# A change to a kernel

A Trainium2 kernel in raw Bass. Each change is traced through the code before it is run; then its result is given, and at the end why.

## The inputs

From the reference program:

~~~python
kernel_name = 'mk_decoder_preln_d4_seqx_r4_24ebf9'
~~~

The reference program's inputs, by name, type and shape:

~~~text
x: float32 [2, 1024, 256]
ctx_1024: float32 [2, 77, 256]
mask_BxS_ff1: float32 [2, 1024]
mask_BxS2_ik0: int32 [2, 77]
L0_attn_w_q: float32 [256, 256]
L0_attn_w_k: float32 [256, 256]
L0_attn_w_v: float32 [256, 256]
L0_attn_w_o: float32 [256, 256]
L0_xattn_Ws: float32 [256, 256]
L0_xattn_W: float32 [256, 256]
L0_xattn_w: float32 [256, 1]
L0_xattn_b: float32 [1, 256]
L0_xattn_Wcw: float32 [1, 256]
L0_xattn_bcw: float32 [1]
L0_xattn_Wcb: float32 [1, 256]
L0_xattn_bcb: float32 [1]
L0_ffn_Wr: float32 [256, 8]
L0_ffn_br: float32 [8]
L0_ffn_W1: float32 [8, 256, 512]
L0_ffn_b1: float32 [8, 512]
L0_ffn_W2: float32 [8, 512, 256]
L0_ffn_b2: float32 [8, 256]
L1_attn_Wk: float32 [256, 256]
L1_attn_bk: float32 [256]
L1_attn_Wq: float32 [256, 256]
L1_attn_bq: float32 [256]
L1_attn_Wv: float32 [256, 256]
L1_attn_bv: float32 [256]
L1_attn_Wp: float32 [256, 256]
L1_attn_bp: float32 [256]
L1_xattn_Wq: float32 [256, 256]
L1_xattn_Wk: float32 [256, 256]
L1_xattn_Wv: float32 [256, 256]
L1_xattn_Wcq: float32 [256, 256]
L1_xattn_Wck: float32 [256, 256]
L1_xattn_Wcv: float32 [256, 256]
L1_xattn_gamma: float32 [256]
L1_xattn_beta: float32 [256]
L1_xattn_W1: float32 [256, 256]
L1_xattn_b1: float32 [256]
L1_ffn_w1: float32 [1024, 256]
L1_ffn_b1: float32 [1024]
L1_ffn_w2: float32 [256, 1024]
L1_ffn_b2: float32 [256]
L2_attn_q_w: float32 [256, 256]
L2_attn_k_w: float32 [256, 256]
L2_attn_v_w: float32 [256, 256]
L2_attn_Wq: float32 [16, 16, 16]
L2_attn_Wk: float32 [16, 16, 16]
L2_attn_g_w: float32 [256, 256]
L2_attn_g_b: float32 [256]
L2_attn_base_decay_logits: float32 [16, 16]
L2_attn_out_w: float32 [256, 256]
L2_attn_out_b: float32 [256]
L2_attn_ln_g: float32 [256]
L2_attn_ln_b: float32 [256]
L2_xattn_Wq: float32 [256, 256]
L2_xattn_bq: float32 [256]
L2_xattn_Wk: float32 [256, 16]
L2_xattn_bk: float32 [16]
L2_xattn_Wv: float32 [256, 16]
L2_xattn_bv: float32 [16]
L2_xattn_Wo: float32 [256, 256]
L2_xattn_bo: float32 [256]
L2_ffn_W_in: float32 [2040, 256]
L2_ffn_b_in: float32 [2040]
L2_ffn_W_out: float32 [256, 2040]
L3_attn_Wq: float32 [256, 1024]
L3_attn_Wk: float32 [256, 1024]
L3_attn_Wv: float32 [256, 1024]
L3_attn_Wb: float32 [256, 8]
L3_attn_Wa: float32 [256, 8]
L3_attn_A_log: float32 [8]
L3_attn_dt_bias: float32 [8]
L3_attn_Wg: float32 [256, 1024]
L3_attn_o_norm_w: float32 [128]
L3_attn_Wo: float32 [1024, 256]
L3_attn_W_fc: float32 [256, 1024]
L3_attn_W_proj: float32 [1024, 256]
L3_xattn_Wqkv: float32 [256, 768]
L3_xattn_bqkv: float32 [768]
L3_xattn_Wqkv_aux: float32 [256, 768]
L3_xattn_bqkv_aux: float32 [768]
L3_xattn_Wo: float32 [256, 256]
L3_xattn_bo: float32 [256]
L3_xattn_g: float32 [16]
L3_ffn_router_w: float32 [8, 256]
L3_ffn_rg: float32 [8, 256, 1024]
L3_ffn_ru: float32 [8, 256, 1024]
L3_ffn_rd: float32 [8, 1024, 256]
L3_ffn_sg: float32 [256, 2048]
L3_ffn_su: float32 [256, 2048]
L3_ffn_sd: float32 [2048, 256]
~~~

## The kernel

This version passes the check below. Parts that the changes do not touch are left out, as marked.

~~~python
from contextlib import ExitStack
import numpy as np
import concourse.bass as bass
from concourse import mybir
P = 128
B = 2
S = 1024
N = B * S
NT = N // P
ST = S // P
D = 256
KC = D // P
# ... lines 13 to 20 left out
AX = mybir.AxisListType
# ... lines 22 to 27 left out
    def ps(self, name, shape, dt=F32):
# ... lines 29 to 82 left out
def norm_transpose(c, name, src, dst_tok=None, dst_T=None, eps=1e-5, gamma=None, beta=None, rms=False, ahead=(), ahead_in=None):
    nc = c.nc
    PAIRS = NT // 2
    with Stage(nc, name) as st:
# ... lines 87 to 96 left out
        with nc.Block() as block:
            @block.sync
            def _(sp):
# ... lines 100 to 104 left out
                elif ahead:
# ... lines 106 to 166 left out
def project_add(c, name, src, w, bias=None, srcT=None, gate=None):
    nc = c.nc
    PAIRS = NT // 2
    with Stage(nc, name) as st:
# ... lines 171 to 173 left out
        rest = st.sb("rest", [P, KC])
        tp = st.ps("tp", [P, 2, 512])
        out = st.ps("out", [P, 4, 512])
        s = {n: st.sem(n) for n in ("w_in", "gated", "rest", "turned", "rowT", "mult", "added")}
# ... lines 178 to 180 left out
        if gate is not None:
            loads.append((rest[:], gate))
        with nc.Block() as block:
# ... lines 184 to 216 left out
            if src is not None:
                @block.scalar
                def _(act):
                    if gate is not None:
                        act.wait_ge(s["w_in"], 16 * len(loads))
                        act.activation(rest[:], rest[:], ACT.Sigmoid, scale=-1.0).then_inc(s["rest"], 1)
                        act.wait_ge(s["rest"], 1)
                    for pr in range(PAIRS):
# ... lines 225 to 230 left out
                        for k in range(KC):
                            last = act.activation(rowT[:, pr % 2, k].rearrange("p j n -> p (j n)"), tp[:, pr % 2, k * 2 * P:(k + 1) * 2 * P],
                                                  ACT.Copy, scale=rest[:, k:k + 1])
# ... lines 234 to 250 left out
HC = 4
SLOT = 32
NC4 = H // HC
def self_attention(c, name, wqk, wv, ao, causal_after, rope, bias, bv=None):
    nc = c.nc
    kinds = wqk.shape[2]
    LH = S // 512
    nU = 2 * LH
    ROW = DH
    CD = HC * DH
    with Stage(nc, name) as st:
# ... lines 262 to 270 left out
        part = st.sb("part", [P, 3, 2, S], BF16)
        stacked = st.sb("stacked", [P, 2, HC, S], BF16)
        place16 = st.sb("place16", [P, HC * 2 * 3, SR], BF16)
        qm = st.sb("qm", [P, HC, S], BF16)
        ident16 = st.sb("ident16", [P, P], BF16)
        v = st.sb("v", [P, ST, HC, SLOT])
        ones_v = st.sb("ones_v", [P, SLOT])
        upper = st.sb("upper", [P, P])
        negmax = st.sb("negmax", [P, ST, HC, 1])
        half = st.sb("half", [P, 2, ST // 2, HC, 1])
        nm_row = st.sb("nm_row", [P, ST, HC, SR], BF16)
        pt = st.sb("pt", [P, 4, 2, 512])
        diag = st.sb("diag", [P, 4, 2, 2, P])
        oT = st.sb("oT", [P, 512])
        recip = st.sb("recip", [P, 4, HC])
# ... lines 286 to 292 stand in the diff
        NU2 = ST * 2 * LH
        MH = HC * ST // 2
        LATE = 3
# ... lines 296 to 302 stand in the diff
                    one(bi * NC4 + ci, bi, ci, False)
            one(LAST, B - 1, NC4 - 1, True)
        def sums_alone(n):
            return causal_after and n < NU2 // LH and n // 2 % ST >= ST // 2
        place = pt[:].rearrange("p a b n -> p (a b n)")[:, 0:HC * 2 * 3 * SR]
        def slot(hd):
            return slice(SLOT * hd, SLOT * hd + SLOT)
        def kind_half(u):
            return 1 - u // LH, u % LH
# ... lines 312 to 314 left out
        with nc.Block() as block:
# ... lines 316 to 332 left out
            def _(pool):
# ... lines 334 to 336 left out
                pool.memset(qm[:], 0.0)
# ... lines 338 to 348 left out
                for it in range(B * NC4):
# ... lines 350 to 355 left out
                    for u in range(nU + 2):
                        if rope is not None and u < nU:
                            pool.wait_ge(s["rot"], it * nU + (u + 1))
                            pool.tensor_tensor(unit(qk[:], u), t1[:, u % 2, :], t2[:, u % 2, :], ALU.add).then_inc(s["sum"], 1)
                        if 1 <= u <= nU:
                            pool.wait_ge(s["p1"], it * nU + u)
                            pool.tensor_tensor(unit(qk[:], u - 1), unit(qk[:], u - 1), unit(part[:, 0], u - 1),
                                               ALU.subtract).then_inc(s["rest"], 1)
                        if u >= 2:
                            pool.wait_ge(s["p2"], it * nU + (u - 1))
                            pool.tensor_tensor(unit(part[:, 2], u - 2), unit(qk[:], u - 2), unit(part[:, 1], u - 2),
                                               ALU.subtract).then_inc(s["p3"], 1)
            @block.tensor
            def _(pe):
                pe.wait_ge(s["init"], 1)
                def project(it, u):
# ... lines 372 to 375 left out
                    elif kinds == 4:
                        pe.wait_ge(s["rot"], it * nU + u)
                    elif u >= 2:
                        pe.wait_ge(s["rot"], it * nU + (u - 1))
                    for g in range(kinds // 2):
                        bank = 6 + g if kinds == 4 else 7 - u % 2
                        for k in range(KC):
                            last = pe.matmul(ps[:, bank, :], w[:, which + 2 * g, k, :],
                                             xb[:, k, h * 512:(h + 1) * 512], start=(k == 0), stop=(k == KC - 1))
# ... lines 385 to 390 stand in the diff
                            last = pe.matmul(ps[:, 4, t * CD:(t + 1) * CD], xb[:, k, t * P:(t + 1) * P],
                                             w_v[:, k, :], start=(k == 0), stop=(k == KC - 1))
                        if t == ST - 1:
                            last.then_inc(s["v_mm"], 1)
                    def maxima(m, bank):
                        hd, t = m % HC, m // HC
                        for h in range(LH):
                            last = pe.matmul(ps[:, bank + h, :], qm[:, hd, t * P:(t + 1) * P], part[:, 0, 1, h * 512:(h + 1) * 512],
                                             start=True, stop=True)
                        last.then_inc(s["mx_mm"], 1)
                    def stack(r):
                        which = 1 if r < 2 * HC else 0
                        hd, h = (r // 2, r % 2) if which else (r % HC, (r - 2 * HC) // HC)
                        if r >= 2:
                            pe.wait_ge(s["stacked"], it * NR + (r - 1))
                        out = ps[0:SR, 6 + r % 2, :]
                        for a in range(3):
                            last = pe.matmul(out, place16[:, (hd * 2 + which) * 3 + a, :], part[:, a, which, h * 512:(h + 1) * 512],
                                             start=(a == 0), stop=(a == 2), skip_group_check=True)
                        if which == 0:
                            for t in range(4):
                                last = pe.matmul(out[:, t * P:(t + 1) * P], nm_row[:, 4 * h + t, hd, :], ident16[:],
                                                 start=False, stop=True, skip_group_check=True)
                        last.then_inc(s["stack"], 1)
                    pe.wait_ge(s["p1"], it * nU + (nU - 1))
                    pe.wait_ge(s["qm"], it * LH + 1)
                    for m in range(EARLY, MH):
                        if m >= EARLY + 2:
                            pe.wait_ge(s["mx_done"], it * (MH - EARLY) + (m - EARLY - 1))
# ... lines 420 to 433 stand in the diff
                    pe.wait_ge(s["nm"], it * 2 + 1)
                    for q in range(HC):
                        stack(2 * HC + q)
                    pe.wait_ge(s["v_ready"], it + 1)
                    def scores(n):
                        qh, kt, pr = n // (2 * ST), (n // 2) % ST, n % 2
                        if n >= 2:
                            pe.wait_ge(s["ex"], it * NU2 + (n - 1))
                        if kt == 0:
                            pe.wait_ge(s["stacked"], it * NR + ((2 + qh) * HC + 2 * pr + 2))
                        if sums_alone(n):
                            t = kt - ST // 2
                            for e in range(2):
                                last = pe.matmul(ps[:, 2 * pr + e, :], stacked[0:SR, 0, 2 * pr + e, t * P:(t + 1) * P],
                                                 stacked[0:SR, 1, 2 * pr + e, S // 2:S], start=True, stop=True)
                            last.then_inc(s["sc"], 1)
                            return
                        for e in range(2):
                            last = pe.matmul(ps[:, 2 * pr + e, :], stacked[0:SR, 1, 2 * pr + e, kt * P:(kt + 1) * P],
                                             stacked[0:SR, 0, 2 * pr + e, qh * 512:(qh + 1) * 512], start=True, stop=True)
                        last.then_inc(s["sc"], 1)
                    def weigh(n):
                        qh, kt = n // (2 * ST), n // 2 % ST
                        pe.wait_ge(s["ex"], it * NU2 + (n + 2))
                        if sums_alone(n):
                            pe.sem_inc(s["pv"], 2)
# ... lines 460 to 462 left out
                        if causal_after and 0 <= j < 4:
                            pe.wait_ge(s["dg"], it * 2 * ST + (2 * kt + 2))
                        parts = []
                        for hd in range(HC):
                            u, e = n + hd // 2, hd % 2
                            src, vv = pt[:, u % 4, e, :], v[:, kt, hd, :]
# ... lines 469 to 478 left out
                        for q, four in enumerate(zip(*parts)):
                            for hd, (lhs, rhs, a, z) in enumerate(four):
                                last = pe.matmul(ps[SLOT * hd:SLOT * hd + SLOT, 4 + qh, a:z], lhs, rhs, start=(kt == 0 and q == 0),
                                                 stop=(kt == last_kt), skip_group_check=True)
                        last.then_inc(s["pv"], 2)
                    def turn(qh):
                        pe.wait_ge(s["oT_ready"], it * LH + (qh + 1))
                        for t in range(4):
                            last = pe.transpose(ps[:, 6, t * P:(t + 1) * P], oT[:, t * P:(t + 1) * P], c.ident[:])
                        last.then_inc(s["o_T"], 1)
                    def second_maxima(n):
                        pe.wait_ge(s["mx_done"], it * (2 * MH) + (MH + n))
                        maxima(MH + n, 6)
                    def half_maxima(m, h, ready):
                        hd, t = m % HC, m // HC
                        pe.matmul(ps[:, 6 + h, :], qm[:, hd, t * P:(t + 1) * P], part[:, 0, 1, h * 512:(h + 1) * 512],
                                  start=True, stop=True).then_inc(ready, 1)
                    def second_maxima(n):
                        for h in range(LH):
# ... lines 498 to 503 stand in the diff
                            pe.wait_ge(s["stacked"], it * NR + 3 * HC)
                        if n < MH:
                            second_maxima(n)
                        if n < NU2:
                            scores(n)
                            scores(n + 1)
                        if n < MH:
                            second_maxima(n + 1)
                        if n >= 2 and n != MH:
                            weigh(n - 2)
                        if n == MH - 2:
                            weigh(n)
                            pe.wait_ge(s["p3"], it * nU + nU)
                            pe.wait_ge(s["nm"], it * 2 + 2)
                            for q in range(HC):
                                stack(3 * HC + q)
                        if n == MH:
                            turn(0)
                        if not final and n in AT:
                            u = AT.index(n)
# ... lines 524 to 531 stand in the diff
            def _(act):
                def first_part(it, u):
                    act.wait_ge(s["sum"] if rope is not None else s["rot"], it * nU + (u + 1))
                    act.activation(unit(part[:, 0], u), unit(qk[:], u), ACT.Copy).then_inc(s["p1"], 1)
                def second_part(it, u):
                    act.wait_ge(s["rest"], it * nU + (u + 1))
                    act.activation(unit(part[:, 1], u), unit(qk[:], u), ACT.Copy).then_inc(s["p2"], 1)
                for u in range(nU + 1):
                    if u < nU:
# ... lines 541 to 543 left out
                def one(it, bi, ci, final):
                    def take(r):
                        which = 1 if r < 2 * HC else 0
                        hd, h = (r // 2, r % 2) if which else (r % HC, (r - 2 * HC) // HC)
                        act.wait_ge(s["stack"], it * NR + (r + 1))
                        act.activation(stacked[0:SR, which, hd, h * 512:(h + 1) * 512], ps[0:SR, 6 + r % 2, :],
                                       ACT.Copy).then_inc(s["stacked"], 1)
                    for q in range(3 * HC):
                        take(q)
                    for n in range(NU2):
                        if n == MH:
                            for q in range(HC):
                                take(3 * HC + q)
                        act.wait_ge(s["sc"], it * NU2 + (n + 1))
                        if n >= 4:
                            act.wait_ge(s["pv"], it * NU2 + (n - 3))
                        if sums_alone(n):
# ... lines 561 to 564 left out
                            last.then_inc(s["ex"], 1)
                        else:
                            act.activation(pt[:, n % 4, :, :], ps[:, 2 * (n % 2):2 * (n % 2) + 2, :], ACT.Exp,
                                           scale=DH ** -0.5).then_inc(s["ex"], 1)
                        if not final and n - 3 in AT:
                            first_part(it + 1, AT.index(n - 3))
                        if not final and n - 5 in AT:
                            second_part(it + 1, AT.index(n - 5))
                passes(act, one)
            @block.vector
            def _(dve):
# ... lines 576 to 578 left out
                def rotate(it, u):
# ... lines 580 to 582 left out
                    dve.wait_ge(s["proj"], it * nU + (u + 1))
                    if rope is not None:
                        src0, src1 = ps[:, 6, :], ps[:, 7, :]
                        if u >= 2:
                            dve.wait_ge(s["sum"], it * nU + (u - 1))
                        if which == 1:
                            dve.scalar_tensor_tensor(out=t1[:, u % 2, :], in0=src0, scalar=b[:, 1:2],
                                                     in1=cs[:, 0, h * 512:(h + 1) * 512], op0=ALU.add, op1=ALU.mult)
                        else:
                            dve.tensor_tensor(t1[:, u % 2, :], src0, cs[:, 0, h * 512:(h + 1) * 512], ALU.mult)
                        dve.tensor_tensor(t2[:, u % 2, :], src1, cs[:, 1, h * 512:(h + 1) * 512], ALU.mult).then_inc(s["rot"], 1)
                    else:
                        dve.tensor_scalar(qk[:, which, h * 512:(h + 1) * 512], ps[:, 7 - u % 2, :], b[:, which:which + 1], None,
                                          ALU.add).then_inc(s["rot"], 1)
                def single_out(it, h):
                    dve.wait_ge(s["p1"], it * nU + (nU - 1 + h))
# ... lines 599 to 608 stand in the diff
                        dve.tensor_reduce(negmax[:, m // HC, m % HC, :], ps[:, bank:bank + 2, :],
                                          AX.XY, ALU.max, negate=True).then_inc(s["mx_done"], 1)
                    def place_maxima(h):
                        nm, row = negmax[:, 4 * h:4 * h + 4], nm_row[:, 4 * h:4 * h + 4]
                        dve.drain()
                        for a in range(3):
                            last = dve.tensor_copy(row[:, :, :, SR - 3 + a:SR - 2 + a], nm)
                            if a < 2:
                                dve.drain()
                                dve.tensor_tensor(nm, nm, row[:, :, :, SR - 3 + a:SR - 2 + a], ALU.subtract)
                                dve.drain()
                        last.then_inc(s["nm"], 1)
                    def half_maximum(n):
                        for h in range(LH):
                            dve.wait_ge(s["half_mm"], it * (LH * MH) + (LH * n + h + 1))
                            dve.tensor_reduce(half[:, h, n // HC, n % HC, :], ps[:, 6 + h, :], AX.X, ALU.max,
# ... lines 625 to 630 stand in the diff
                    if bv is not None:
                        vb = bv_sb[:].rearrange("p (a h d) -> p a h d", a=1, h=HC).broadcast_to([P, ST, HC, DH])
                        dve.tensor_tensor(v[:, :, :, 0:DH], vsrc, vb, ALU.add).then_inc(s["v_ready"], 1)
                    else:
                        dve.tensor_copy(v[:, :, :, 0:DH], vsrc).then_inc(s["v_ready"], 1)
                    def finish(qh):
                        dve.wait_ge(s["pv"], it * NU2 + NU2 // LH * (qh + 1))
                        dve.tensor_copy(oT[:], ps[:, 4 + qh, :]).then_inc(s["oT_ready"], 1)
                        dve.wait_ge(s["o_T"], it * LH + (qh + 1))
# ... lines 640 to 649 left out
                        dve.tensor_tensor(dst, o[:, :, :, 0:DH], r4, ALU.mult).then_inc(s["o_done"], 1)
                    for n in range(NU2):
                        qh, kt, pr = n // (2 * ST), (n // 2) % ST, n % 2
                        j = kt - 4 * qh
                        if n < MH:
                            half_maximum(n)
                        if n == MH - 1:
                            dve.drain()
                            dve.tensor_tensor(negmax[:, ST // 2:ST], half[:, 0], half[:, 1], ALU.min)
                            place_maxima(1)
                        if causal_after and 0 <= j < 4:
                            dve.wait_ge(s["ex"], it * NU2 + (n + 1))
                            if n >= 4:
                                dve.wait_ge(s["pv"], it * NU2 + (n - 3))
                            for z, mask in enumerate((c.lower, upper)):
                                mk = mask[:].rearrange("p (a n) -> p a n", a=1).broadcast_to([P, 2, P])
                                last = dve.tensor_tensor(diag[:, n % 4, z, :, :], pt[:, n % 4, :, j * P:(j + 1) * P],
                                                         mk, ALU.mult)
                            last.then_inc(s["dg"], 1)
                        if n == NU2 // LH + 1:
                            finish(0)
                        if not final and n - 1 in AT:
                            rotate(it + 1, AT.index(n - 1))
                        if not final and n == AT[2] + 3:
# ... lines 674 to 679 stand in the diff
    for dst, src in pairs:
        sp.dma_start(dst, src).then_inc(sem, 16)
    return 16 * len(pairs)
def row_bcast(v, n, parts=P):
    return v.rearrange("(a n) -> a n", a=1).broadcast_to([parts, n])
def linear_T(c, name, srcT, jobs, width=N):
    nc = c.nc
    step = min(512, width)
    nb = width // step
    with Stage(nc, name) as st:
        ps = st.ps("ps", [P, 8, 512])
# ... lines 691 to 762 left out
def rope_T(c, name, srcT, weights, per_chunk):
    nc = c.nc
    with Stage(nc, name) as st:
        ps = st.ps("ps", [P, 8, 512])
        t12 = st.sb("t12", [P, 4, 2, 512])
        cs, sbs = weights[:2]
        proj, rot, summed = (st.sem(n, primed=n != "proj") for n in ("proj", "rot", "summed"))
# ... lines 770 to 772 left out
        with nc.Block() as block:
            @block.tensor
            def _(pe):
                with pe.Fori(0, B) as bi:
                    for i, (h, q, m) in enumerate(units):
                        pe.wait_ge(rot, bi * U + (i - 2) if i >= 4 else bi * U + 1)
# ... lines 779 to 784 left out
            def _(dve):
                with dve.Fori(0, B) as bi:
                    for i, (h, q, m) in enumerate(units):
# ... lines 788 to 797 left out
                        last.then_inc(rot, 1)
            @block.gpsimd
            def _(pool):
                with pool.Fori(0, B) as bi:
                    for i, (h, q, m) in enumerate(units):
                        pool.wait_ge(rot, bi * U + (i + 2))
                        pool.tensor_tensor(sbs[q][2][:, m, bass.ds(bi * S + h * 512, 512)], t12[:, i % 4, 0, :],
                                           t12[:, i % 4, 1, :], ALU.add).then_inc(summed, 1)
def linear_tok(c, name, srcT, w, dst=None, bias=None, resid=None, relu=False, tiles=NT, rows=P):
    nc = c.nc
    M = w.shape[1]
    with Stage(nc, name) as st:
        ps = st.ps("ps", [P, 4, 512])
# ... lines 811 to 817 left out
        with nc.Block() as block:
# ... lines 819 to 834 left out
            def _(dve):
                dve.wait_ge(w_in, total)
                for t in range(tiles):
# ... lines 838 to 852 left out
                    elif resid is not None:
# ... lines 854 to 857 left out
def additive_attention(c, name, feat, feT, txb, sw, sb_rows):
# ... lines 859 to 861 left out
    with Stage(nc, name) as st:
# ... lines 863 to 884 left out
        with nc.Block() as block:
# ... lines 886 to 919 left out
            def _(dve):
# ... lines 921 to 926 left out
                with dve.Fori(0, B) as bi:
# ... lines 928 to 938 left out
                    for q in range(2):
                        last = dve.tensor_reduce(nmax[:, q * G:(q + 1) * G], rT_ps[:, q, 0:G * S2].rearrange("p (t n) -> p t n", t=G),
                                                 AX.X, ALU.max, negate=True)
                    last.then_inc(s["nmax"], 1)
                    dve.wait_ge(s["exp"], bi + 2)
                    dve.tensor_reduce(sums[:, 0, :], e[:], AX.X, ALU.add)
# ... lines 945 to 948 left out
                    dve.tensor_reduce(sums[:, 1:3, :], es[:], AX.X, ALU.add)
# ... lines 950 to 980 left out
        ps = st.ps("ps", [P, 2, 512])
# ... lines 982 to 1003 left out
def route(c, name, srcT, w, wgt, bias=None, top=1, idx=None, wsel=None, eid=None, steps=None, empty=None, ahead=()):
    nc = c.nc
    with Stage(nc, name) as st:
# ... lines 1007 to 1009 left out
        L = st.sb("L", [P, NT, E])
# ... lines 1011 to 1028 left out
        before = st.sb("before", [P, NT, E])
# ... lines 1030 to 1041 left out
        with nc.Block() as block:
# ... lines 1043 to 1091 left out
            def _(dve):
# ... lines 1093 to 1104 left out
                def choose(i):
                    dve.tensor_reduce(m[:, i, :, 0], L[:], AX.X, ALU.max)
# ... lines 1107 to 1115 left out
                    dve.tensor_reduce(rk[:, :, 0], sel[:, i], AX.X, ALU.max)
# ... lines 1117 to 1133 left out
                if top == 1:
# ... lines 1135 to 1138 left out
                    dve.tensor_reduce(tot[:, 0, :, 0], p_[:], AX.X, ALU.add)
# ... lines 1140 to 1145 left out
                    dve.tensor_reduce(full[:], over[:], AX.X, ALU.add)
# ... lines 1147 to 1156 left out
                    dve.tensor_reduce(owner[:], past[:], AX.X, ALU.add)
# ... lines 1158 to 1164 left out
                    dve.tensor_reduce(at[:, :, 0], tmp[:], AX.X, ALU.add)
# ... lines 1166 to 1177 left out
                dve.tensor_reduce(tot[:, 0, :, 0], tmp[:], AX.X, ALU.add)
# ... lines 1179 to 1191 left out
                for i in range(2):
                    for src, dst in ((L[:], at), (wgt[:, :, 0:E], wsel)):
                        dve.tensor_tensor(tmp[:], sel[:, i], src, ALU.mult)
                        dve.drain()
                        dve.tensor_reduce(dst[:, :, i], tmp[:], AX.X, ALU.add)
                        dve.drain()
                dve.tensor_copy(idx[:], at[:])
def experts(c, name, srcT, wgt, n_experts, inner, w1, w2, gate=None, b1=None, square=False, beside=None, more=None, held=None):
# ... lines 1200 to 1203 left out
    with Stage(nc, name) as st:
# ... lines 1205 to 1208 left out
        ps = st.ps("ps", [P, 8, 512])
# ... lines 1210 to 1214 left out
        with nc.Block() as block:
# ... lines 1216 to 1263 left out
            def _(act):
                with act.Fori(0, n_experts // J) as i:
                    for u in range(UI):
                        j = u // NB
                        for m in range(MI):
# ... lines 1269 to 1275 left out
                            elif gate is None:
# ... lines 1277 to 1321 left out
        ps = st.ps("ps", [P, 8, 512])
# ... lines 1323 to 1591 left out
def softplus_attention(c, name, qT, kT, v, out):
    nc = c.nc
    units = [(b, qb, j) for b in range(B) for qb in range(S // 512) for j in range(4 * (qb + 1))]
    R = 3
    with Stage(nc, name) as st:
        la = st.sb("la", [P, R, 512])
        wt = st.sb("wt", [P, R, 512])
        ps = st.ps("ps", [P, R, 512])
        po = st.ps("po", [P, 2, 2, 512])
        s = {n: st.sem(n) for n in ("score", "abs", "log", "w", "pv", "read")}
# ... lines 1602 to 1605 left out
        with nc.Block() as block:
            @block.tensor
            def _(pe):
# ... lines 1609 to 1616 left out
                def weigh(u):
# ... lines 1618 to 1626 left out
                    last.then_inc(s["pv"], 1)
# ... lines 1628 to 1645 left out
            def _(dve):
                def copy_out(o):
                    b, qb = order[o]
                    dve.wait_ge(s["pv"], blocks[(b, qb)][-1] + 1)
                    dve.tensor_copy(out[:, b * ST + 4 * qb:b * ST + 4 * qb + 4, :].rearrange("p (g t) d -> p g (t d)", g=2),
                                    po[:, o % 2, :, :]).then_inc(s["read"], 1)
                for u, (b, qb, j) in enumerate(units):
                    dve.wait_ge(s["abs"], u + 1)
                    if u >= R:
                        dve.wait_ge(s["pv"], u - R + 1)
# ... lines 1656 to 1661 left out
                    if jj >= 0:
                        dve.drain()
                        dg = wt[:, u % R, jj * P:(jj + 1) * P]
                        last = dve.tensor_tensor(dg, dg, c.lower[:], ALU.mult)
# ... lines 1666 to 1670 left out
def softmax_attention(c, name, qT, kT, v, out, resid, causal):
    nc = c.nc
    with Stage(nc, name) as st:
        upper = st.sb("upper", [P, P])
        nm = st.sb("nm", [P, 2, 2])
# ... lines 1676 to 1678 left out
        ps = st.ps("ps", [P, 2, 2, 512])
        pTp = st.ps("pTp", [P, 2, 512])
        po = st.ps("po", [P, 2, 512])
        s = {n: st.sem(n) for n in ("mask", "score", "nmax", "exp", "turned", "copied", "pv", "out")}
# ... lines 1683 to 1685 left out
        with nc.Block() as block:
# ... lines 1687 to 1693 left out
            def _(pe):
# ... lines 1695 to 1714 left out
                def weigh(t):
# ... lines 1716 to 1724 left out
                    last.then_inc(s["pv"], 1)
# ... lines 1726 to 1733 left out
            def _(act):
                def exponent(t):
# ... lines 1736 to 1739 left out
                    act.activation(p_[:, t % 2, 0:nk], ps[:, t % 2].rearrange("p g n -> p (g n)")[:, 0:nk], ACT.Exp, scale=D ** -0.5,
                                   bias=nm[:, t % 2, 1:2], accum_out=total[:, t % 3, 0:1]).then_inc(s["exp"], 1)
                def copy(t):
                    k0, nk = keys(t)
                    act.wait_ge(s["turned"], t + 1)
                    if t >= 2:
                        act.wait_ge(s["pv"], t - 1)
# ... lines 1747 to 1756 left out
            def _(dve):
                dve.wait_ge(s["mask"], 1)
                def top(t):
# ... lines 1760 to 1762 left out
                    if causal:
                        dg = flat[:, nk - P:nk]
                        dve.tensor_tensor(dg, dg, upper[:], ALU.add)
                        dve.drain()
                    dve.tensor_reduce(nm[:, t % 2, 0:1], flat[:, 0:nk], AX.X, ALU.max, negate=True)
                    dve.drain()
                    dve.tensor_scalar(nm[:, t % 2, 1:2], nm[:, t % 2, 0:1], D ** -0.5, None, ALU.mult).then_inc(s["nmax"], 1)
                def finish(t):
# ... lines 1771 to 1773 left out
                    dve.wait_ge(s["pv"], t + 1)
# ... lines 1775 to 1798 left out
def quantize_weights(c, name, w, dst, size):
# ... lines 1800 to 1802 left out
    with Stage(nc, name) as st:
        w_sb = st.sb("w", [P, k_, M])
        part = st.sb("part", [P, 2])
        ps = st.ps("ps", [P, 8])
        w_in, summed, total = st.sem("w_in"), st.sem("summed"), st.sem("total")
        with nc.Block() as block:
# ... lines 1809 to 1813 left out
            def _(pe):
                pe.wait_ge(summed, 1)
                pe.matmul(ps[:, 0:1], c.ones[:], part[:, 0:1], start=True, stop=True).then_inc(total, 1)
            @block.vector
            def _(dve):
                dve.wait_ge(w_in, 16)
                dve.tensor_reduce(part[:, 0:1], w_sb[:], AX.XY, ALU.add, apply_absolute_value=True).then_inc(summed, 1)
# ... lines 1821 to 1823 left out
                dve.reciprocal(part[:, 1:2], size[:])
                dve.drain()
                dve.tensor_scalar(w_sb[:], w_sb[:], part[:, 1:2], -1.0, ALU.mult, ALU.max)
# ... lines 1827 to 1830 left out
def quantized_ffn(c, name, r, w1q, s1, w2q, s2, b1, b2):
# ... lines 1832 to 1834 left out
    with Stage(nc, name) as st:
# ... lines 1836 to 1847 left out
        ps = st.ps("ps", [P, 2, 2, 512])
# ... lines 1849 to 1856 left out
        with nc.Block() as block:
# ... lines 1858 to 1862 left out
            def _(dve):
                dve.tensor_copy(idb[:], c.ident[:])
                dve.tensor_reduce(am[:, 0, :], r[:], AX.X, ALU.max, apply_absolute_value=True)
# ... lines 1866 to 1886 left out
                dve.tensor_reduce(am2[:, 0, :], g[:], AX.X, ALU.max, apply_absolute_value=True)
# ... lines 1888 to 1965 left out
        ps = st.ps("ps", [P, 2, 4, 512])
# ... lines 1967 to 2070 left out
def cross_heads(c, name, qT, kT, wv, bv, outT, clip=None, gate=None):
    nc = c.nc
    HK = P // DH
    HG = HK // 2
    W = HK * S2
    WP = CROSS_CHUNKS * P
    QT = 4
    LAG = 3 if clip is None else 4
    EB = 4 if clip is None else 6
    with Stage(nc, name) as st:
# ... lines 2081 to 2088 left out
        sc = st.sb("sc", [P, 3, HK, S2])
        ex = st.sb("ex", [P, EB, WP])
# ... lines 2091 to 2093 left out
        ps = st.ps("ps", [P, 2, 2, 512])
        tp = st.ps("tp", [P, 2, 512])
        po = st.ps("po", [P, 2, 512])
        names = ("w_in", "padded", "spread", "kb", "v_mm", "v_add", "vb", "gate", "score", "read", "top", "shift", "exp", "sums", "even", "turned", "copied", "pv", "out")
# ... lines 2098 to 2108 left out
        with nc.Block() as block:
# ... lines 2110 to 2114 left out
            def _(pool):
# ... lines 2116 to 2118 left out
                pool.memset(ex[:, :, W:WP], 0.0).then_inc(s["padded"], 1)
# ... lines 2120 to 2126 left out
                def even(u):
                    pool.wait_ge(s["sums"], u + 1)
                    e = ex[:, u % EB, 0:W].rearrange("p (h n) -> p h n", h=HK)
                    r = sm[:, u % 2, :].rearrange("p (h a) -> p h a", a=1).broadcast_to([P, HK, S2])
                    pool.tensor_tensor(e, e, r, ALU.mult).then_inc(s["even"], 1)
                for u in range(U + 1):
                    if u < U and clip is not None:
                        pool.wait_ge(s["top"], u + 1)
                        m = mx[:, u % 3, :].rearrange("p (h a) -> p h a", a=1).broadcast_to([P, HK, S2])
                        pool.tensor_tensor(sc[:, u % 3], sc[:, u % 3], m, ALU.subtract).then_inc(s["shift"], 1)
# ... lines 2137 to 2142 left out
            def _(pe):
# ... lines 2144 to 2167 left out
                def turn(u):
# ... lines 2169 to 2173 left out
                    for ch in range(CROSS_CHUNKS):
                        last = pe.transpose(tp[:, ch // 4, (ch % 4) * P:(ch % 4 + 1) * P], ex[:, u % EB, ch * P:(ch + 1) * P], c.ident[:])
                    last.then_inc(s["turned"], 1)
                def weigh(g, chunks):
# ... lines 2178 to 2187 left out
                    if chunks[-1] == CROSS_CHUNKS - 1:
                        last.then_inc(s["pv"], 1)
# ... lines 2190 to 2200 left out
            def _(act):
# ... lines 2202 to 2206 left out
                def copy(u):
                    g, j = u // QT, u % QT
                    act.wait_ge(s["turned"], u + 1)
                    if g >= 2:
                        act.wait_ge(s["pv"], g - 1)
                    act.activation(eT[:, g % 2, :, j * P:(j + 1) * P], tp[:].rearrange("p a n -> p (a n)")[:, 0:WP].rearrange("p (c n) -> p c n", n=P),
                                   ACT.Copy).then_inc(s["copied"], 1)
                def bring(g):
                    q, k, _ = units[g * QT]
                    act.wait_ge(s["pv"], g + 1)
                    act.activation(outT[:, k, q * QT * P:(q + 1) * QT * P], po[:, g % 2, :], ACT.Copy,
                                   scale=1.0 if gate is None else g_sb[:, k:k + 1]).then_inc(s["out"], 1)
                for u in range(U + 2 * QT + 2):
                    if LAG <= u < U + LAG:
                        copy(u - LAG)
                    if u < U:
# ... lines 2223 to 2225 left out
                        act.activation(ex[:, u % EB, 0:W], sc[:, u % 3].rearrange("p h n -> p (h n)"), ACT.Exp,
# ... lines 2227 to 2230 left out
            def _(dve):
# ... lines 2232 to 2238 left out
                def value(i):
                    dve.wait_ge(s["v_mm"], i + 1)
                    dve.tensor_tensor(vflat[:, 2 * i:2 * i + 2, :], vslots[i].rearrange("p (e n) -> p e n", e=2),
                                      bv_sb[:].broadcast_to([P, 2, D]), ALU.add).then_inc(s["v_add"], 1)
                def top(u):
# ... lines 2244 to 2246 left out
                    o, src = sc[:, u % 3].rearrange("p (g h) n -> p g (h n)", g=2), ps[:, u % 2, :, 0:HG * S2]
                    m = mx[:, u % 3, :].rearrange("p (h a) -> p h a", a=1).broadcast_to([P, HK, S2])
                    if clip is not None:
                        dve.tensor_scalar(o, src, clip, -clip, ALU.min, ALU.max).then_inc(s["read"], 1)
                        dve.drain()
                        dve.tensor_reduce(mx[:, u % 3, :], sc[:, u % 3], AX.X, ALU.max).then_inc(s["top"], 1)
                        return
                    src = src.rearrange("p g (h n) -> p g h n", h=HG)
                    dve.tensor_reduce(mx[:, u % 3, :].rearrange("p (g h) -> p g h", g=2), src, AX.X, ALU.max)
                    dve.drain()
                    for g in range(2):
                        last = dve.tensor_tensor(sc[:, u % 3, g * HG:(g + 1) * HG, :], src[:, g], m[:, g * HG:(g + 1) * HG, :], ALU.subtract)
                    last.then_inc(s["shift"], 1)
                def total(u):
# ... lines 2261 to 2263 left out
                    dve.tensor_reduce(sm[:, u % 2, :], ex[:, u % EB, 0:W].rearrange("p (h n) -> p h n", h=HK), AX.X, ALU.add)
# ... lines 2265 to 2267 left out
                for u in range(U + late):
                    if u < U:
                        top(u)
                    if u == 1:
                        for i in range(CROSS_CHUNKS):
                            value(i)
# ... lines 2274 to 2288 left out
        ps = st.ps("ps", [P, 4, 512])
# ... lines 2290 to 2422 left out
DK = 128
# ... lines 2424 to 2431 left out
        ps = st.ps("ps", [P, 4, 512])
# ... lines 2433 to 2473 left out
def delta_project(c, name, head, w_sb, coef, hc, qkvg, bgk, kT, qT, qgT):
    nc = c.nc
    with Stage(nc, name) as st:
        NH = NT // 2
# ... lines 2478 to 2481 left out
        ps = st.ps("ps", [P, 4, 512])
        tp = st.ps("tp", [P, 4, 512])
        s = {n: st.sem(n) for n in ("proj", "silu", "ss", "sd", "k", "q", "hc", "turned", "copied", "qg")}
        with nc.Block() as block:
# ... lines 2486 to 2525 left out
            def _(dve):
# ... lines 2527 to 2530 left out
                def norms(h):
                    ts = slice(h * NH, (h + 1) * NH)
                    for g in (2 * h, 2 * h + 1):
# ... lines 2534 to 2537 left out
                        dve.tensor_reduce(ss[:, 4 * g:4 * g + 4, :], sq[:, g % 2].rearrange("p t (w d) -> p t w d", w=2), AX.X, ALU.add)
# ... lines 2539 to 2545 left out
                    dve.tensor_tensor(k, k, ss[:, ts, 1:2].broadcast_to(half), ALU.mult).then_inc(s["k"], 1)
                    dve.drain()
                    dve.tensor_tensor(q, q, ss[:, ts, 0:1].broadcast_to(half), ALU.mult).then_inc(s["q"], 1)
# ... lines 2549 to 2555 left out
                half = [P, NH, DK]
                def col(v):
                    return v.rearrange("p (t a) -> p t a", a=1).broadcast_to(half)
# ... lines 2559 to 2563 left out
def delta_invert(c, name, head, w, w_o, w_sb, wo_sb, masks, hc, qkvg, bgk, kT, qT, U, WT, PT):
    nc = c.nc
    STEPS = 13
    with Stage(nc, name) as st:
        def four(n):
            return st.sb(n, [P, 2, 4, P])
        gs, bs, Dm, DT, L, LT, n1, n1T, n2, n2T, T, TT, X, Lm = (four(n) for n in (
            "gs", "bs", "D", "DT", "L", "LT", "n1", "n1T", "n2", "n2T", "T", "TT", "X", "Lm"))
        ps = st.ps("ps", [P, 2, 3, 512])
# ... lines 2573 to 2582 left out
        with nc.Block() as block:
# ... lines 2584 to 2589 left out
            def _(pe):
                for r in range(2):
                    for n in range(STEPS):
                        for g in range(2):
# ... lines 2594 to 2617 left out
                            elif n == 1:
                                turn(0, L)
                                last = turn(1, Dm)
                            elif n == 2:
# ... lines 2622 to 2624 left out
                            elif n == 3:
# ... lines 2626 to 2628 left out
                            elif n == 4:
                                mm(0, of(n1), of(n1T))
                                last = mm(2, of(n1T), of(T))
                            elif n == 5:
                                last = mm(2, of(n2T), of(T))
                            elif n in (6, 8, 10):
# ... lines 2635 to 2638 left out
                            elif n in (7, 9):
                                mm(0, of(TT), of(X))
                                last = mm(1, of(X), of(TT))
                            elif n == 11:
                                last = mm(1, of(X), of(TT))
# ... lines 2644 to 2648 left out
            def _(act):
                for r in range(2):
                    for n in range(STEPS):
                        for g in range(2):
# ... lines 2653 to 2659 left out
                            elif n == STEPS - 1:
# ... lines 2661 to 2788 left out
        ps = st.ps("ps", [P, 4, 512])
# ... lines 2790 to 2860 left out
    for hd in range(HC):
# ... lines 2862 to 3142 left out
def l3_ffn(c):
    nc, d = c.nc, c.dram
    half = d["l3f_sg"].shape[2]
# ... lines 3146 to 3208 left out
~~~

## The check

Each version is built for the chip and then run in the instruction-level simulator with its race detector on. The run must end, and the outputs must be finite and agree with the reference within bounds. A version can fail by a data race, a semaphore race, a deadlock, NaN or inf, wrong values, a read of memory that it has not written, or a refusal by the build. The simulator fills memory that was never written with NaN and refuses most reads of bytes that still belong to an earlier tile. The race detector takes semaphore waits and drains, with what follows from them, as order. Queue order serves between TensorE's matmuls and transposes, except in the row-tile case below; on another engine it does not order a compute instruction's write after an earlier compute instruction's read, whatever the distance. It also counts as data races, when nothing orders them, two engines on one PSUM bank and 32-partition quadrant, reads included; two matmuls from different row tiles of one tiling mode into one bank and quadrant; and two Pool instructions in which different Q7 cores both read or both write the same 16 partitions, the cores being counted from each operand's start partition. A wait on an engine's compute instruction covers its earlier compute instructions. Most reads of SBUF or PSUM bytes last written under another tensor's name are refused, padding included.

## Change 1, to the kernel above

~~~diff
--- before.py
+++ after.py
@@ -286,7 +286,7 @@
         later = st.sb("later", [P, 4, HC])
         ps = st.ps("ps", [P, 8, 512])
         names = ("w_in", "c_in", "x_ready", "init", "proj", "rot", "sum", "v_mm", "v_ready",
-                 "mx_mm", "mx_done", "nm", "p1", "rest", "p2", "p3", "half_mm", "half_done", "qm", "stack", "stacked", "sc", "ex", "dg", "pv", "oT_ready", "o_T", "o_done", "pv_used")
+                 "mx_mm", "mx_done", "nm", "p1", "rest", "p2", "p3", "half_mm", "half_done", "early_mm", "early_done", "qm", "stack", "stacked", "sc", "ex", "dg", "pv", "oT_ready", "o_T", "o_done", "pv_used")
         s = {n: st.sem(n, primed=n in ("v_mm", "o_done",)) for n in names}
         C_IN = 32 if rope is not None else 16
         WI = 64 if bv is not None else 48
@@ -296,7 +296,8 @@
         NR = 4 * HC
         LAST = B * NC4 - 1
         AT = [n + (2 if rope is not None else 0) for n in range(NU2 // LH, NU2 // LH + 2 * nU, 2)]
-        EARLY = 0
+        FROM = AT[2] + 6
+        EARLY = NU2 + 2 - FROM
         def passes(eng, one):
             for bi in range(B):
                 with eng.Fori(0, NC4 if bi < B - 1 else NC4 - 1) as ci:
@@ -385,6 +386,15 @@
                     last.then_inc(s["proj"], 1)
                 for u in range(nU):
                     project(0, u)
+                pe.wait_ge(s["rot"], nU)
+                pe.wait_ge(s["qm"], 1)
+                for e in range(EARLY):
+                    for h in range(LH):
+                        if e >= 1:
+                            pe.wait_ge(s["early_done"], LH * e + h - 1)
+                        hd, t = e % HC, e // HC
+                        pe.matmul(ps[:, 6 + h, :], qm[:, hd, t * P:(t + 1) * P], part[:, 0, 1, h * 512:(h + 1) * 512],
+                                  start=True, stop=True).then_inc(s["early_mm"], 1)
                 def one(it, bi, ci, final):
                     def value(t):
                         for k in range(KC):
@@ -420,14 +430,15 @@
                         if m == EARLY + 1:
                             pe.wait_ge(s["rot"], it * nU + nU)
                         maxima(m, 2 * (m % 2))
-                        if m == 0:
+                        if m == EARLY:
                             pe.wait_ge(s["o_done"], it * LH + 1)
-                        if m < ST:
-                            value(m)
-                        elif m < MH - LATE:
-                            if m == ST:
-                                pe.wait_ge(s["p3"], it * nU + 2)
-                            stack(m - ST)
+                        if m - EARLY < ST:
+                            value(m - EARLY)
+                        if m == EARLY + 1:
+                            pe.wait_ge(s["p3"], it * nU + 2)
+                            pe.wait_ge(s["early_done"], (it + 1) * (LH * EARLY))
+                        if m > EARLY and m - EARLY <= 2 * HC - LATE:
+                            stack(m - EARLY - 1)
                     for r in range(2 * HC - LATE, 2 * HC):
                         stack(r)
                     pe.wait_ge(s["p3"], it * nU + 3)
@@ -498,6 +509,11 @@
                             if n >= 1:
                                 pe.wait_ge(s["half_done"], it * (LH * MH) + (LH * n + h - 1))
                             half_maxima(MH + n, h, s["half_mm"])
+                    def early_maxima(e):
+                        for h in range(LH):
+                            if e >= 1:
+                                pe.wait_ge(s["early_done"], (it + 1) * (LH * EARLY) + (LH * e + h - 1))
+                            half_maxima(e, h, s["early_mm"])
                     for n in range(0, NU2 + 2, 2):
                         if n == 0:
                             pe.wait_ge(s["qm"], it * LH + 2)
@@ -524,8 +540,14 @@
                             if u == (0 if kinds == 4 else 1):
                                 pe.wait_ge(s["o_done"], it * LH + 2)
                             project(it + 1, u)
+                        if not final and n >= FROM:
+                            if n == FROM:
+                                pe.wait_ge(s["rot"], (it + 1) * nU + nU)
+                                pe.wait_ge(s["qm"], (it + 1) * LH + 1)
+                            early_maxima(n - FROM)
+                            early_maxima(n - FROM + 1)
                     if not final:
-                        pe.wait_ge(s["rot"], (it + 1) * nU + nU)
+                        pe.wait_ge(s["early_done"], (it + 2) * (LH * EARLY))
                     turn(1)
                 passes(pe, one)
             @block.scalar
@@ -599,10 +621,17 @@
                     for hd in range(HC):
                         last = dve.tensor_copy(qm[slot(hd), hd, h * 512:(h + 1) * 512], part[slot(hd), 0, 0, h * 512:(h + 1) * 512])
                     last.then_inc(s["qm"], 1)
+                def early_maximum(it, e):
+                    for h in range(LH):
+                        dve.wait_ge(s["early_mm"], it * (LH * EARLY) + (LH * e + h + 1))
+                        dve.tensor_reduce(half[:, h, e // HC, e % HC, :], ps[:, 6 + h, :], AX.X, ALU.max,
+                                          negate=True).then_inc(s["early_done"], 1)
                 for u in range(nU):
                     rotate(0, u)
                 single_out(0, 0)
                 single_out(0, 1)
+                for e in range(EARLY):
+                    early_maximum(0, e)
                 def one(it, bi, ci, final):
                     def maximum(m, bank):
                         dve.wait_ge(s["mx_mm"], it * (MH - EARLY) + (m - EARLY + 1))
@@ -625,6 +654,11 @@
                                               negate=True).then_inc(s["half_done"], 1)
                     for m in range(EARLY, MH):
                         maximum(m, 2 * (m % 2))
+                    dve.drain()
+                    a, z = EARLY // HC, EARLY % HC
+                    dve.tensor_tensor(negmax[:, 0:a], half[:, 0, 0:a], half[:, 1, 0:a], ALU.min)
+                    if z:
+                        dve.tensor_tensor(negmax[:, a, 0:z], half[:, 0, a, 0:z], half[:, 1, a, 0:z], ALU.min)
                     place_maxima(0)
                     dve.wait_ge(s["v_mm"], it + 2)
                     vsrc = ps[:, 4, :].rearrange("p (t h d) -> p t h d", t=ST, h=HC)
@@ -674,6 +708,10 @@
                             single_out(it + 1, 0)
                         if not final and n == AT[3] + 5:
                             single_out(it + 1, 1)
+                        if not final and n >= FROM + 1:
+                            early_maximum(it + 1, n - FROM - 1)
+                    if not final:
+                        early_maximum(it + 1, EARLY - 1)
                     finish(1)
                 passes(dve, one)
 def load_weights(sp, pairs, sem):
~~~

### Trace

**1. The diff, hunk by hunk.**
- Names: semaphores `early_mm` and `early_done` are added, neither primed.
- Constants: `EARLY = 0` becomes `FROM = AT[2] + 6`, `EARLY = NU2 + 2 - FROM`.
- PE prologue: after `project(0, u)`, half-width maxima for e in `range(EARLY)` go to banks 6 and 7. They wait on `rot`, `qm`, `early_done` and increment `early_mm`.
- PE `one`, first loop: `value` and `stack` are re-indexed by `m - EARLY`, and a wait on `early_done` is added.
- PE: new `early_maxima(e)`, banks 6 and 7.
- PE main loop: two `early_maxima` per trip from n = FROM. The wait before `turn(1)` becomes `early_done`.
- DVE prologue: new `early_maximum(it, e)` writes `half` and increments `early_done`; it is run for all e.
- DVE `one`: `negmax` rows below EARLY come from `half` by `ALU.min`, ahead of `place_maxima(0)`.
- DVE main loop: `early_maximum(it + 1, n - FROM - 1)` for n >= FROM + 1, plus one for `EARLY - 1` after the loop.

**2. Constants.** S = 1024 gives ST = 8, LH = 2, nU = 4, NU2 = 8·2·2 = 32, MH = 16, NR = 16. Without rope AT = [16, 18, 20, 22], FROM = 26, EARLY = 8. With rope AT = [18, 20, 22, 24], FROM = 28, EARLY = 6. Both values of EARLY are even, so `2 * (m % 2)` still starts at bank 0 on both engines.

**3. Prologue.** Are banks 6 and 7 free? `pe.wait_ge(s["rot"], nU)` follows all four reads by `rotate`. Is `part[:, 0, 1]` ready? Units 0 and 1 are kind 1, and the wait on `qm` 1 follows `single_out(0, 0)`, which waited `p1` >= 3. Bank 6+h is reused for e after `early_done` >= 2e+h-1, which is exactly the count after reduction (e-1, h). DVE runs e = 0..7, raising `early_done` to 16 (12 with rope). PE issues the same number. The prologue balances.

**4. First loop of `one`, it = 0.** Without rope m = 8..15: `value(0..7)` all run, so `v_mm` is incremented at t = 7. `stack` runs for m-EARLY = 1..5, giving r = 0..4, and the loop after it gives r = 5, 6, 7. With rope m = 6..15: `value(0..7)` and the same stacks. Before `stack(0)` writes bank 6, `early_done` >= (it+1)·16 shows every early read finished. `mx_done` waits are it·8 + (m-9) from m = 10, and DVE's `maximum` supplies one per m. This closes.

**5. Building `negmax`.** `dve.drain()` stands before the reads of `half`. Without rope a = 2, z = 0, so one instruction covers rows 0 and 1. With rope a = 1, z = 2, where `negmax[:, 1, 0:2]` and `half[:, 0, 1, 0:2]` are both [P, 2, 1]. Both halves hold negated maxima, so `min` is right. `place_maxima(0)` opens with a drain, which orders these writes before its copies and these reads before `half_maximum(0)` overwrites `half`. No fault here.

**6. Does an early write to `half` for the next trip collide with the read at n = 15?** The read is followed by the drain in `place_maxima(1)`, and early writes start at n = 27. `single_out(it + 1, 1)` at n = 27 writes `qm` columns 512 and up, while early matmuls read t = 0 and 1, columns 0..255. These are disjoint.

**7. Do the counts of the main loops match?** PE loops `for n in range(0, NU2 + 2, 2)`, so n reaches 32. Without rope, n = 26, 28, 30, 32 give e = 0..7, which is EARLY = 8 pairs and 16 increments of `early_mm`. DVE loops `for n in range(NU2)`, so n stops at 31. `n >= FROM + 1` gives n = 27..31, e = 0, 1, 2, 3, 4. The tail call is `early_maximum(it + 1, EARLY - 1)`, e = 7. Reductions e = 5 and e = 6 are never issued. With rope, DVE gives e = 0, 1, 2 and then 5, so 3 and 4 are missing. The diff's context prints `single_out` directly before the new lines, inside this same loop, and no other caller for `it + 1` is printed.

**8. Following the semaphores, it = 0, without rope, base 16.**
- PE n = 26: e = 1, h = 0 and 1 need `early_done` 17 and 18. DVE n = 27 supplies them after `ex` 28, whose `scores(27)` was issued earlier in the same PE trip. This passes.
- PE n = 28: e = 2 and 3 need up to 22. DVE n = 28 and 29 supply 20 and 22; their `ex` 29 and 30 come from `scores(28)` and `scores(29)`. This passes.
- PE n = 30: e = 4 and 5 need up to 26. DVE n = 30 and 31 (e = 3, 4) bring the count to 24 and then 26. `early_mm` now stands at 16 + 12 = 28.
- PE n = 32: e = 6, h = 0 waits for `early_done` >= 16 + 12 - 1 = 27. The value is 26.
- DVE, past its loop, is in `early_maximum(1, 7)`, h = 0, waiting for `early_mm` >= 16 + 14 + 1 = 31. The value is 28.

PE cannot issue e = 6 until DVE increments, and DVE cannot reduce until PE issues e = 7. No other printed line increments either semaphore.

**9. Rope form, base 12.** PE at e = 4, h = 0 waits for 12 + 7 = 19, while three reductions give 18. DVE waits for `early_mm` >= 12 + 10 + 1 = 23, while PE has issued 12 + 8 = 20. It is the same cycle.

**10. Could `not final` hide it?** With B = 2 there are at least two iterations, so the first is not final and runs this code.

**11. Weighing.** The places traced before the stall (bank reuse, `half`, `negmax`, `qm`) are ordered by printed waits and drains, so no earlier race is expected. The stall depends on counts alone and is met on every schedule at the end of the first iteration. The forecast is a deadlock between TensorE on `early_done` and VectorE on `early_mm`, caused by two reductions per iteration that the DVE loop never reaches.

Verdict before the run: it deadlocks (chance of passing: 3 in 100).

### Result

The version deadlocked.

~~~text
DeadlockException: Deadlock detected!
simulate(): machine quiescent with 9 timeline(s) still parked — deadlock:
  Core 0: PE waits for DVE, DVE waits for PE.
  The program has branches, so an instruction said to be still to come may never run.
  Core 0: PE is stuck at I-1280 (Matmult, kernel.py:505): l0a_early_done (Sem136) is 18 and must be >= 19. DVE I-3566 (TensorReduce, kernel.py:627) adds 1 on each pass of its loop, and DVE is stuck in that loop at I-3598; 15 more instructions would add to it.
  Core 0: DVE is stuck at I-3598 (TensorReduce, kernel.py:627): l0a_early_mm (Sem135) is 20 and must be >= 23. PE I-1207 (Matmult, kernel.py:505) adds 1 on each pass of its loop, and PE is stuck in that loop at I-1280; 23 more instructions would add to it.
  Core 0: ACT is stuck at I-2533 (Activation, kernel.py:571): l0a_stack (Sem138) is 16 and must be >= 17. PE I-617 (Matmult, kernel.py:418) adds 1 on each pass of its loop, and PE is stuck in that loop at I-1280; 47 more instructions would add to it.
  Core 0: SP is stuck at I-276 (EventSemaphore, just before kernel.py:326): l0a_v_mm (Sem124) is 2 and must be >= 3. PE I-684 (Matmult, kernel.py:401) adds 1 on each pass of its loop, and PE is stuck in that loop at I-1280; 2 more instructions would add to it.
  Core 0: PL is stuck at I-377 (EventSe
~~~

## Trying a fix

Step 7 finds the fault, and step 9 gives the message's rope numbers: `l0a_early_done` 18 of 19, `l0a_early_mm` 20 of 23. The single tail call `early_maximum(it + 1, EARLY - 1)` skips e = 3 and 4. The tail must reduce every e from `NU2 - FROM - 1` to `EARLY - 1`.

~~~diff
--- before.py
+++ after.py
@@ -712,5 +712,6 @@
                             early_maximum(it + 1, n - FROM - 1)
                     if not final:
-                        early_maximum(it + 1, EARLY - 1)
+                        for e in range(NU2 - FROM - 1, EARLY):
+                            early_maximum(it + 1, e)
                     finish(1)
                 passes(dve, one)
~~~

With rope the tail now reduces e = 3, 4, 5, so `early_done` gains 12 per iteration; without rope it reduces 5, 6, 7 and gains 16. The last trip's `weigh(30)` precedes the final early matmuls, and `turn(1)` follows them, so no new cycle is seen. Bank 6 is free for `stack(0)` after the `o_done` and `early_done` waits. The remaining risk is a later race in the re-indexed first loop that the deadlock hid. Chance of passing: 88 in 100.

The patched version passed the check.

The pass confirms that the skipped reductions were the fault. The patch cures it: every early matmul now has its reduction, and nothing of the change is given up, though no chip ran it. "The tail must reduce every e" is too strong: reducing more inside VectorE's loop would also do. The run does not prove the hunks one by one.

## Why change 1 failed

The deciding rule comes from the code: every increment that a wait counts must be issued. Before the change, `EARLY = 0` gave both engines one list, `for m in range(EARLY, MH):`, with no tail call, so the differing bounds of the main loops carried no early maxima. A chip would hang too, since the Trainium skill's page on debugging hangs lists unsatisfiable semaphore waits as a cause; that is not run.

The trace in hindsight. The forecast was right. Step 7 decided it by setting the two loop bounds side by side, and step 9's rope figures are those in the message, which settles which form stalled. Step 8's non-rope figures recount correctly but are not shown by the message.

One statement in step 8 is too broad: "DVE n = 27 supplies them after `ex` 28". The printed `ex` wait stands under `if causal_after and 0 <= j < 4:`, so it and the step's `ex` 29 and 30 apply only with `causal_after`; the stall does not depend on them. The n = 27 of step 6 and the `early_done` factor 16 of step 4 are the figures without rope; with rope, the form that stalled, they are 29 and 12, and both arguments still hold. Step 11's place, the end of the first iteration, fits `l0a_stack` at 16 with ScalarE already waiting for 17. The patched version passed, so no second fault stood behind the deadlock in this check.

To carry over. When work is handed between two engines inside loops of different bounds or strides, list the indices that each side issues, the tail calls included, and check that every count that a wait on either side asks for is reached, through the last trip.
